# A change to a kernel

A Trainium2 kernel in Tile. Each change is traced through the code before it is run; then its result is given, and at the end why.

## The inputs

From the reference program:

~~~python
kernel_name = 'mk_conv_seq_d2_conv_nchw64_a5f704'
~~~

The reference program's inputs, by name, type and shape:

~~~text
x: float32 [8, 64, 64, 64]
L0_conv_wq: float32 [64, 64]
L0_conv_bq: float32 [64]
L0_conv_wk: float32 [64, 64]
L0_conv_bk: float32 [64]
L0_conv_wv: float32 [64, 64]
L0_conv_bv: float32 [64]
L1_conv_move1: float32 [1, 64, 1, 1]
L1_conv_w1: float32 [64, 64, 1, 1]
L1_conv_cb1: float32 [64]
L1_conv_gamma1: float32 [64]
L1_conv_beta1: float32 [64]
L1_conv_rm1: float32 [64]
L1_conv_rv1: float32 [64]
L1_conv_move3: float32 [1, 64, 1, 1]
L1_conv_w3: float32 [64, 64, 3, 3]
L1_conv_cb3: float32 [64]
L1_conv_gamma3: float32 [64]
L1_conv_beta3: float32 [64]
L1_conv_rm3: float32 [64]
L1_conv_rv3: float32 [64]
L1_conv_move5: float32 [1, 64, 1, 1]
L1_conv_w5: float32 [64, 64, 5, 5]
L1_conv_cb5: float32 [64]
L1_conv_gamma5: float32 [64]
L1_conv_beta5: float32 [64]
L1_conv_rm5: float32 [64]
L1_conv_rv5: float32 [64]
L1_conv_gw: float32 [64, 16]
L1_conv_gb: float32 [64]
~~~

## The kernel

This version passes the check below.

~~~python
from contextlib import ExitStack
import concourse.bass as bass
import concourse.tile as tile
from concourse import mybir
from concourse._compat import with_exitstack
from concourse.masks import make_identity
F32 = mybir.dt.float32
BF16 = mybir.dt.bfloat16
I32 = mybir.dt.int32
AF = mybir.ActivationFunctionType
ALU = mybir.AluOpType
AX = mybir.AxisListType
PSUM = bass.MemoryType.PSUM
P = 128
C = 64
HH = 64
N = HH * HH
KS = (1, 3, 5)
QB = 512
NQ = N // QB
NK = N // P
ROWS = QB // HH
H = C
BN_EPS = 1e-5
TAPS = [[(r, m) for r in range(k) for m in range((k + 1) // 2)] for k in KS]
N_PAIRS = sum(len(t) for t in TAPS)
LOW, HIGH = 1e-20, 1e20
@with_exitstack
def conv_seq_kernel(ctx, tc, x, wq, wk, wv, vecs, w1, w3, w5, wt2, gw, out):
    nc = tc.nc
    n_pairs = x.shape[0] * x.shape[1] // P
    xf = x.rearrange("b c h w -> (b c) (h w)")
    of = out.rearrange("b c h w -> (b c) (h w)")
    img = [slice(0, C), slice(C, P)]
    cp = ctx.enter_context(tc.tile_pool(name="const", bufs=1))
    xp = ctx.enter_context(tc.tile_pool(name="xp", bufs=2))
    bp = ctx.enter_context(tc.tile_pool(name="blocks", bufs=10))
    ep = ctx.enter_context(tc.tile_pool(name="ep", bufs=4))
    fp = ctx.enter_context(tc.tile_pool(name="fp", bufs=1))
    sm = ctx.enter_context(tc.tile_pool(name="small", bufs=2))
    ps_s = ctx.enter_context(tc.tile_pool(name="ps_s", bufs=2, space=PSUM))
    ps_a = ctx.enter_context(tc.tile_pool(name="ps_a", bufs=1, space=PSUM))
    ps_m = ctx.enter_context(tc.tile_pool(name="ps_m", bufs=2, space=PSUM))
    def m_tile(name):
        return ps_m.tile([P, QB], F32, tag="m", name=name)
    def load_x(name, rows):
        xt = xp.tile([P, N], F32, tag="x", name=f"x_{name}")
        for c in range(4):
            nc.sync.dma_start(out=xt[:, bass.ts(c, N // 4)], in_=xf[rows, bass.ts(c, N // 4)])
        return xt
    wq_s = cp.tile([P, P], F32, tag="wq", name="wq_s")
    wk_s = cp.tile([P, P], F32, tag="wk", name="wk_s")
    wv_s = cp.tile([P, P], F32, tag="wv", name="wv_s")
    gw_s = cp.tile([P, P], F32, tag="gw", name="gw_s")
    vec = cp.tile([P, 21], F32, tag="vec", name="vec")
    for t, src in ((wq_s, wq), (wk_s, wk), (vec, vecs), (wv_s, wv)):
        nc.scalar.dma_start(out=t, in_=src)
    w_all = xp.tile([P, 35 * C], F32, tag="x", name="w_all")
    w_two = xp.tile([P, N_PAIRS, 2, C], F32, tag="v", name="w_two")
    xt = load_x("0", slice(0, P))
    taps = [slice(0, C), slice(C, 10 * C), slice(10 * C, 35 * C)]
    for n in (2, 1, 0):
        for h in range(2):
            nc.sync.dma_start(
                out=w_all[img[h], taps[n]], in_=(w1, w3, w5)[n].rearrange("o i a b -> o (i a b)")
            )
    nc.sync.dma_start(out=w_two, in_=wt2)
    nc.sync.dma_start(out=gw_s, in_=gw)
    move, cb, gamma = vec[:, 0:3], vec[:, 3:6], vec[:, 6:9]
    beta, rm, rv = vec[:, 9:12], vec[:, 12:15], vec[:, 15:18]
    bq_s, bv_s, gb_s = vec[:, 18:19], vec[:, 19:20], vec[:, 20:21]
    ones = cp.tile([P, P], F32, tag="ones", name="ones")
    nc.vector.memset(ones, 1.0)
    ident = cp.tile([P, P], F32, tag="ident", name="ident")
    make_identity(nc, ident)
    wu = cp.tile([P, P], F32, tag="wu", name="wu")
    nc.gpsimd.memset(wu, 0.0)
    fit = cp.tile([P, 2, n_pairs * (NQ + 1)], F32, tag="fit", name="fit")
    lim = cp.tile([P, 2], F32, tag="lim", name="lim")
    nc.vector.memset(lim[:, 0:1], -LOW)
    nc.vector.memset(lim[:, 1:2], HIGH)
    wt = [cp.tile([P, len(tp), 2, C], BF16, tag=f"wt{n}", name=f"wt{n}") for n, tp in enumerate(TAPS)]
    for t in wt:
        nc.gpsimd.memset(t, 0.0)
    pads = [k // 2 for k in KS]
    sy = [None] + [
        cp.tile([P, 2, HH + k - 1, HH + k - 1], BF16, tag=f"s{k}", name=f"s{k}") for k in KS[1:]
    ]
    for t, pad in zip(sy[1:], pads[1:]):
        nc.gpsimd.memset(t[:, :, 0:pad, :], 0.0)
        nc.gpsimd.memset(t[:, :, HH + pad :, :], 0.0)
        nc.gpsimd.memset(t[:, :, pad : HH + pad, 0:pad], 0.0)
        nc.gpsimd.memset(t[:, :, pad : HH + pad, HH + pad :], 0.0)
    mm = cp.tile([P, P], F32, tag="mm", name="mm")
    kb = cp.tile([P, 1], F32, tag="kb", name="kb")
    bv2 = cp.tile([P, 1], F32, tag="bv2", name="bv2")
    ngb = cp.tile([P, 1], F32, tag="ngb", name="ngb")
    inv = cp.tile([P, 3], F32, tag="inv", name="inv")
    def projections():
        t = m_tile("mm_p")
        nc.tensor.matmul(t[:, 0:P], wq_s, wk_s, start=True, stop=True)
        nc.tensor.matmul(t[:, P : P + 1], wk_s, bq_s, start=True, stop=True)
        nc.vector.tensor_copy(mm, t[:, 0:P])
        nc.vector.tensor_copy(kb, t[:, P : P + 1])
        nc.vector.tensor_scalar(bv2, bv_s, 2.0, None, ALU.mult)
        nc.vector.tensor_scalar(ngb, gb_s, -1.0, None, ALU.mult)
        nc.vector.tensor_scalar(inv, rv, BN_EPS, None, ALU.add)
        nc.scalar.activation(inv, inv, AF.Sqrt)
    sf = cp.tile([P, 3], F32, tag="sf", name="sf")
    nm = cp.tile([P, 3], F32, tag="nm", name="nm")
    def weight_mean(n):
        one = slice(n, n + 1)
        nc.vector.tensor_reduce(nm[:, one], w_all[:, taps[n]], AX.X, ALU.add, negate=True)
        nc.vector.tensor_scalar(nm[:, one], nm[:, one], 1.0 / (C * KS[n] ** 2), None, ALU.mult)
    def weight_scale(n):
        one = slice(n, n + 1)
        nc.vector.tensor_reduce(
            sf[:, one], w_all[:, taps[n]], AX.X, ALU.add, apply_absolute_value=True
        )
        nc.vector.tensor_scalar(sf[:, one], sf[:, one], 1.0 / (C * KS[n] ** 2), None, ALU.mult)
    scale = cp.tile([P, 3], F32, tag="scale", name="scale")
    sh3 = cp.tile([P, 3], F32, tag="sh3", name="sh3")
    shift = cp.tile([P, 1], F32, tag="shift", name="shift")
    def norms():
        nc.vector.reciprocal(inv, inv)
        nc.vector.tensor_tensor(inv, inv, gamma, ALU.mult)
        nc.vector.tensor_tensor(scale, inv, sf, ALU.mult)
        nc.vector.tensor_tensor(sh3, cb, rm, ALU.subtract)
        nc.vector.tensor_tensor(sh3, sh3, inv, ALU.mult)
        nc.vector.tensor_tensor(sh3, sh3, beta, ALU.add)
        nc.vector.tensor_reduce(shift, sh3, AX.X, ALU.add)
    first_of = [0, len(TAPS[0]), len(TAPS[0]) + len(TAPS[1]), N_PAIRS]
    diag = cp.tile([C, 3, C], F32, tag="diag", name="diag")
    nmb = cp.tile([P, 3, C], F32, tag="nmb", name="nmb")
    def mean_rows():
        for n in range(3):
            nc.vector.tensor_scalar(diag[:, n, :], ident[0:C, 0:C], nm[0:C, n : n + 1], None, ALU.mult)
    def mean_rows_out():
        pm = m_tile("nmb_p")
        nc.tensor.matmul(
            pm[:, 0 : 3 * C], ones[0:C, :], diag.rearrange("p n c -> p (n c)"), start=True, stop=True
        )
        nc.vector.tensor_copy(nmb, pm[:, 0 : 3 * C].rearrange("p (n c) -> p n c", c=C))
    def centre(n):
        ws = w_two[:, first_of[n] : first_of[n + 1]].rearrange("p t b c -> p (t b) c")
        nc.vector.tensor_tensor(
            ws, ws, nmb[:, n : n + 1, :].broadcast_to([P, 2 * len(TAPS[n]), C]), ALU.add
        )
    def weight_signs(n):
        k, h = KS[n], KS[n] // 2
        ws = w_two[:, first_of[n] : first_of[n + 1]].rearrange("p (r m) b c -> p r m b c", r=k)
        wn = wt[n].rearrange("p (r m) b c -> p r m b c", r=k)
        if h:
            nc.scalar.activation(
                wn[:, :, 0:h].rearrange("p r m b c -> p r (m b c)"),
                ws[:, :, 0:h].rearrange("p r m b c -> p r (m b c)"),
                AF.Sign,
            )
        for b in range(2):
            nc.scalar.activation(wn[img[b], :, h, b, :], ws[img[b], :, h, b, :], AF.Sign)
    class Pair:
        def __init__(self, name, xt):
            self.name, self.x = name, xt
            self.xs = sm.tile([P, 4], F32, tag="xs", name=f"xs_{name}")
            self.q, self.x2, self.s, self.y1, self.z, self.acc = {}, {}, {}, {}, {}, {}
            self.es, self.r = {}, {}
        def tile(self, pool, tag, i, shape=(P, QB), dtype=F32):
            return pool.tile(list(shape), dtype, tag=tag, name=f"{tag}_{self.name}_{i}")
        def mean_part(self, c):
            nc.vector.tensor_reduce(self.xs[:, c : c + 1], self.x[:, bass.ts(c, N // 4)], AX.X, ALU.add)
        def mean_scores(self):
            self.pm = m_tile(f"pm_{self.name}")
            for c in range(4):
                nc.tensor.matmul(
                    self.pm[:, 0:1], mm, self.xs[:, c : c + 1], start=(c == 0), stop=(c == 3)
                )
        def mean_scores_out(self):
            self.mx = self.tile(sm, "mx", 0, (P, 1))
            nc.vector.tensor_scalar(self.mx, self.pm[:, 0:1], 1.0 / N, None, ALU.mult)
        def value_weights(self):
            self.v = self.tile(xp, "v", 0, (P, NK, P))
            wx = self.wx = self.tile(sm, "wx", 0, (P, C + 1))
            for b in range(2):
                nc.vector.tensor_copy(wx[img[b], 0:C], wv_s[img[b], img[b]])
            nc.vector.tensor_tensor(wx[:, C : C + 1], self.mx, kb, ALU.add)
        def values(self, g, unary=True):
            pv = ps_s.tile([P, 2, QB], F32, tag="s", name=f"pv_{self.name}_{g}")
            w = C + 1
            for i in range(4):
                for h in range(2):
                    for b in range(2):
                        nc.tensor.matmul(
                            pv[img[h], b, i * w : (i + 1) * w],
                            self.x[img[b], bass.ds((4 * g + i) * P + h * H, H)],
                            self.wx[img[b], :],
                            start=True,
                            stop=True,
                        )
            pvv = pv[:, :, 0 : 4 * w].rearrange("p b (t c) -> p b t c", c=w)
            nc.scalar.copy(
                self.v[:, 4 * g : 4 * g + 4, :].rearrange("p t (b c) -> p b t c", b=2),
                pvv[:, :, :, 0:C],
            )
            if unary:
                if g == 0:
                    self.eu = self.tile(sm, "eu", 0, (P, 2, NK))
                nc.scalar.activation(
                    self.eu[:, :, 4 * g : 4 * g + 4], pvv[:, :, :, C], AF.Exp
                )
        def unary_part(self, g):
            t = self.tile(sm, "cl", g)
            tv = t.rearrange("p (t b c) -> p b t c", b=2, c=C)
            nc.vector.tensor_tensor(
                tv,
                self.v[:, 4 * g : 4 * g + 4, :].rearrange("p t (b c) -> p b t c", b=2),
                self.eu[:, :, 4 * g : 4 * g + 4].unsqueeze(3).broadcast_to([P, 2, 4, C]),
                ALU.mult,
            )
            if g == 0:
                self.vu = t
            else:
                if g == 1:
                    old, self.vu = self.vu, self.tile(fp, "vu", 0)
                else:
                    old = self.vu
                nc.vector.tensor_tensor(self.vu, old, t, ALU.add)
        def unary_sum(self):
            su = self.tile(sm, "su2", 0, (P, 2))
            nc.vector.tensor_reduce(su, self.eu, AX.X, ALU.add)
            self.eub = self.tile(sm, "cl", "s")[:, 0:P]
            for b in range(2):
                nc.vector.tensor_scalar(self.eub[:, img[b]], ones[:, 0:C], su[:, b : b + 1], None, ALU.mult)
        def unary_end(self):
            po = self.po = m_tile(f"po_{self.name}")
            for t in range(4):
                nc.tensor.matmul(
                    po[:, 0:1], self.vu[:, bass.ts(t, P)], ones[:, 0:1], start=(t == 0), stop=(t == 3)
                )
            nc.tensor.matmul(po[:, 1:2], self.eub, ones[:, 0:1], start=True, stop=True)
        def unary_out(self):
            su = self.tile(sm, "su", 0, (P, 1))
            nc.vector.reciprocal(su, self.po[:, 1:2])
            self.check(su, n_pairs * NQ + int(self.name))
            self.ou = self.tile(sm, "ou", 0, (P, 1))
            nc.vector.scalar_tensor_tensor(self.ou, self.po[:, 0:1], su, bv2, ALU.mult, ALU.add)
        def shifted_unary(self):
            u = self.tile(sm, "u", 0, (P, 1))
            nc.vector.tensor_tensor(u, self.mx, kb, ALU.add)
            for b in range(2):
                nc.vector.tensor_scalar(wu[img[b], img[b]], ones[img[b], 0:C], u[img[b]], None, ALU.mult)
            us = self.tile(sm, "us", 0, (P, NQ))
            ux = self.tile(sm, "ux", 0, (P, NQ))
            um = self.tile(sm, "um", 0, (P, NQ))
            def logits(nb, again):
                pu = m_tile(f"pu_{self.name}_{nb}_{again}")
                nc.tensor.matmul(pu, wu, self.x[:, bass.ts(nb, QB)], start=True, stop=True)
                return pu
            for nb in range(NQ):
                nc.vector.tensor_reduce(um[:, nb : nb + 1], logits(nb, 0), AX.X, ALU.max)
            top = self.tile(sm, "top", 0, (P, 1))
            nc.vector.tensor_reduce(top, um, AX.X, ALU.max, negate=True)
            for nb in range(NQ):
                one = slice(nb, nb + 1)
                eu = self.tile(sm, "cl", f"e{nb}")
                nc.scalar.activation(eu, logits(nb, 1), AF.Exp, bias=top, accum_out=us[:, one])
                nc.vector.scalar_tensor_tensor(
                    eu, eu, 1.0, self.x[:, bass.ts(nb, QB)], ALU.mult, ALU.mult, accum_out=ux[:, one]
                )
            su = self.tile(sm, "su", 1, (P, 1))
            xu = self.tile(sm, "xu", 0, (P, 1))
            nc.vector.tensor_reduce(su, us, AX.X, ALU.add)
            nc.vector.tensor_reduce(xu, ux, AX.X, ALU.add)
            nc.vector.reciprocal(su, su)
            nc.vector.tensor_tensor(xu, xu, su, ALU.mult)
            po = m_tile(f"pw_{self.name}")
            nc.tensor.matmul(po[:, 0:1], wv_s, xu, start=True, stop=True)
            self.ou = self.tile(sm, "ou", 0, (P, 1))
            nc.vector.tensor_tensor(self.ou, po[:, 0:1], bv2, ALU.add)
        def check(self, r, i):
            w = r.shape[-1]
            for side in range(2):
                junk = self.tile(sm, "ck", f"{i}_{side}", dtype=BF16)
                nc.scalar.activation(
                    junk[:, 0:w],
                    r,
                    AF.Sign,
                    bias=lim[:, side : side + 1],
                    scale=1.0 - 2.0 * side,
                    accum_out=fit[:, side, i : i + 1],
                )
        def queries(self, qb):
            self.pq = m_tile(f"pq_{self.name}_{qb}")
            nc.tensor.matmul(self.pq, mm, self.x[:, bass.ts(qb, QB)], start=True, stop=True)
        def queries_out(self, qb):
            self.q[qb] = self.tile(sm, "q", qb)
            nc.vector.tensor_scalar(self.q[qb], self.pq, self.mx, None, ALU.subtract)
        def scores(self, qb, j, neg=None):
            ps = ps_s.tile([P, 2, QB], F32, tag="s", name=f"ps_{self.name}_{qb}_{j}")
            for h in range(2):
                for b in range(2):
                    nc.tensor.matmul(
                        ps[img[h], b, :],
                        self.x[img[b], bass.ds(j * P + h * H, H)],
                        self.q[qb][img[b], :],
                        start=True,
                        stop=neg is None,
                    )
            if neg is not None:
                for b in range(2):
                    nc.tensor.matmul(ps[:, b, :], ones[img[b], :], neg[img[b], :], start=False, stop=True)
            e = ep.tile([P, 2, QB], F32, tag="e", name=f"e_{self.name}_{qb}_{j}")
            nc.scalar.activation(e, ps, AF.Exp, scale=1.0 / 8.0)
            return e
        def weighted(self, qb, j, e):
            if j == 0:
                self.acc[qb] = ps_a.tile([P, 2, QB], F32, tag="acc", name=f"acc_{self.name}_{qb}")
            for b in range(2):
                for h in range(2):
                    nc.tensor.matmul(
                        self.acc[qb][img[b], h, :],
                        self.v[img[h], j, img[b]],
                        e[img[h], b, :],
                        start=(j == 0),
                        stop=(j == NK - 1),
                    )
        def summed(self, qb, j, e):
            if j == 0:
                self.first = e
            elif j == 1:
                self.es[qb] = self.tile(sm, "es", qb, (P, 2, QB))
                nc.vector.tensor_tensor(self.es[qb], self.first, e, ALU.add)
            else:
                nc.vector.tensor_tensor(self.es[qb], self.es[qb], e, ALU.add)
        def weighted_out(self, qb):
            acc = self.acc[qb]
            self.acc[qb] = self.tile(fp, "o", qb, (P, 2, QB))
            nc.scalar.copy(self.acc[qb], acc)
        def sums(self, qb):
            self.sums_p = m_tile(f"su_{self.name}_{qb}")
            es = self.es.pop(qb)
            for b in range(2):
                nc.tensor.matmul(self.sums_p[img[b], :], ones[:, 0:C], es[:, b, :], start=True, stop=True)
        def reciprocals(self, qb, part):
            if part == 0:
                self.r[qb] = self.tile(fp, "r", qb)
            c = bass.ts(part, P)
            nc.vector.reciprocal(self.r[qb][:, c], self.sums_p[:, c])
        def added(self, qb):
            self.x2[qb] = self.tile(bp, "x2", qb)
            nc.vector.tensor_tensor(self.x2[qb], self.acc[qb][:, 0, :], self.acc[qb][:, 1, :], ALU.add)
        def finish(self, qb, cols=slice(0, QB)):
            x2 = self.x2[qb][:, cols]
            nc.vector.tensor_tensor(x2, x2, self.r[qb][:, cols], ALU.mult)
            nc.vector.scalar_tensor_tensor(
                x2, x2, self.ou, self.x[:, bass.ts(qb, QB)][:, cols], ALU.add, ALU.add
            )
        def check_block(self, qb):
            self.check(self.r[qb], int(self.name) * NQ + qb)
        def signs(self, qb):
            self.y1[qb] = sm.tile([P, QB], BF16, tag="y1", bufs=4, name=f"y1_{self.name}_{qb}")
            nc.scalar.activation(self.y1[qb], self.x2[qb], AF.Sign, bias=move[:, 0:1])
        def signs_wide(self, qb, n, b, r0=0, r1=ROWS):
            pad, w = pads[n], HH + KS[n] - 1
            rows = slice(qb * ROWS + r0 + pad, qb * ROWS + r1 + pad)
            flat = sy[n].rearrange("p b h w -> p b (h w)")
            a, z = rows.start * w, rows.stop * w
            nc.scalar.activation(
                sy[n][img[b], b, rows, pad : pad + HH],
                self.x2[qb][img[b], r0 * HH : r1 * HH].rearrange("p (h w) -> p h w", w=HH),
                AF.Sign,
                bias=move[img[b], n : n + 1],
            )
            nc.sync.dma_start(out=flat[img[1 - b], b, a - 1 : z - 1], in_=flat[img[b], b, a:z])
        def conv(self, qb, n, z):
            self.z[n] = z
            for b in range(2):
                if n == 0:
                    nc.tensor.matmul(z[img[b], :], wt[0][:, 0, b, :], self.y1[qb], start=True, stop=True)
            if n == 0:
                return
            for i, (r, m) in enumerate(TAPS[n]):
                for b in range(2):
                    nc.tensor.matmul(
                        z[img[b], :].rearrange("p (h w) -> p h w", w=HH),
                        wt[n][:, i, b, :],
                        sy[n][:, b, bass.ds(qb * ROWS + r, ROWS), 2 * m : 2 * m + HH],
                        start=(i == 0),
                        stop=(i == len(TAPS[n]) - 1),
                    )
        def convs(self, qb, pool, tag):
            self.conv(qb, 0, m_tile(f"z0_{self.name}_{qb}"))
            z = pool.tile([P, 2, QB], F32, tag=tag, name=f"z_{self.name}_{qb}")
            self.conv(qb, 1, z[:, 0, :])
            self.conv(qb, 2, z[:, 1, :])
            for n in range(3):
                self.conv_out(qb, n)
        def conv_out(self, qb, n):
            if n == 0:
                self.s[qb] = self.tile(bp, "sb", qb)
                nc.scalar.activation(self.s[qb], self.z[0], AF.Identity, bias=shift, scale=scale[:, 0:1])
                if qb == 0:
                    self.gap = self.tile(sm, "gap", 0, (P, NQ))
                return
            gap = dict(accum_out=self.gap[:, qb : qb + 1]) if n == 2 else {}
            nc.vector.scalar_tensor_tensor(
                self.s[qb], self.z[n], scale[:, n : n + 1], self.s[qb], ALU.mult, ALU.add, **gap
            )
        def gate_mean(self):
            self.ga = self.tile(sm, "ga", 0, (P, 1))
            nc.vector.tensor_reduce(self.ga, self.gap, AX.X, ALU.add)
        def gate(self):
            pg = m_tile(f"pg_{self.name}")
            nc.tensor.matmul(pg[:, 0:1], gw_s, self.ga, start=True, stop=True)
            self.gt = self.tile(sm, "gt", 0, (P, 1))
            nc.scalar.activation(self.gt, pg[:, 0:1], AF.Exp, bias=ngb, scale=-1.0 / N)
            nc.vector.tensor_scalar(self.gt, self.gt, 1.0, None, ALU.add)
            nc.vector.reciprocal(self.gt, self.gt)
        def store(self, qb, rows):
            s = self.s.pop(qb)
            nc.vector.scalar_tensor_tensor(s, s, self.gt, self.x2.pop(qb), ALU.mult, ALU.add)
            nc.sync.dma_start(out=of[rows, bass.ts(qb, QB)], in_=s)
    def rows_of(pr):
        return slice(pr * P, (pr + 1) * P)
    def attend(pairs):
        pending = None
        n_blocks = n_pairs * NQ
        def block(g):
            return pairs[g // NQ], g % NQ
        def plan(g):
            at = {}
            def put(i, f, *a):
                at.setdefault(i, []).append((f, a))
            pr, qb = divmod(g, NQ)
            def nx():
                return pairs[pr + 1]
            if g >= 1:
                p, b = block(g - 1)
                put(0, p.weighted_out, b)
            if qb == 3 and pr >= 1:
                put(0, pairs[pr - 1].gate)
            if qb == 4 and pr + 1 < n_pairs:
                put(0, lambda: nx().mean_scores())
                put(0, lambda: nx().mean_scores_out())
                put(1, lambda: nx().value_weights())
            if qb == 0 and pr >= 1 or g == 1:
                put(0, pairs[g // NQ].unary_end)
                put(2, pairs[g // NQ].unary_out)
            if g == 2:
                put(0, mean_rows_out)
            if g + 1 < n_blocks:
                if qb < NQ - 1:
                    put(0, pairs[pr].queries, qb + 1)
                    put(0, pairs[pr].queries_out, qb + 1)
                else:
                    put(0, lambda: nx().queries(0))
                    put(0, lambda: nx().queries_out(0))
            if g >= 3:
                put(0, block(g - 3)[0].convs, block(g - 3)[1], ps_a, "acc")
            if g >= 1:
                put(0, p.sums, b)
                for part in range(4):
                    put(4 + 2 * part, p.reciprocals, b, part)
                put(12, p.added, b)
                put(14, p.finish, b)
                for i in range(4):
                    put(17 + i, p.signs_wide, b, 2 - i // 2, i % 2)
                put(21, p.signs, b)
                put(23, p.check_block, b)
            if qb == 2 and pr >= 1:
                put(20, pairs[pr - 1].gate_mean)
            if qb == 3 and pr >= 1:
                for i in range(NQ):
                    put(3 + 3 * i, pairs[pr - 1].store, i, rows_of(pr - 1))
            if g == 0:
                for i in range(NQ):
                    put(max(4 * i - 1, 0), pairs[0].values, i)
                    put(4 * i + 1, pairs[0].unary_part, i)
                put(31, pairs[0].unary_sum)
                for i, n in enumerate((2, 1, 0)):
                    put(8 + 8 * i, weight_mean, n)
                    put(12 + 8 * i, weight_scale, n)
            if g == 1:
                put(10, norms)
                put(11, mean_rows)
            if g == 2:
                for n in range(3):
                    put(12 + 5 * n, centre, n)
                    put(14 + 5 * n, weight_signs, n)
            if pr + 1 < n_pairs:
                if qb == 2:
                    def begin():
                        pairs[pr + 1] = Pair(str(pr + 1), load_x(str(pr + 1), rows_of(pr + 1)))
                    put(1, begin)
                if qb == 3:
                    for c in range(4):
                        put(14 + 4 * c, lambda c=c: nx().mean_part(c))
                if qb >= 4:
                    for h in range(2):
                        i = 2 * (qb - 4) + h
                        put(14 + 8 * h, lambda i=i: nx().values(i))
                        put(17 + 8 * h, lambda i=i: nx().unary_part(i))
                    if qb == NQ - 1:
                        put(28, lambda: nx().unary_sum())
            if g == n_blocks - 1:
                put(26, lambda: pairs[-1].convs(NQ - 3, ps_s, "s"))
            return at
        for g in range(n_blocks):
            pr, qb = divmod(g, NQ)
            at = plan(g)
            p = pairs[pr]
            for j in range(NK):
                new = (p, qb, j, p.scores(qb, j))
                if pending is not None:
                    pending[0].weighted(*pending[1:])
                    pending[0].summed(*pending[1:])
                for f, a in at.pop(j, ()):
                    f(*a)
                pending = new
            assert not at, at.keys()
        pending[0].weighted(*pending[1:])
        pending[0].summed(*pending[1:])
        p, b = pairs[-1], NQ - 1
        p.weighted_out(b)
        p.sums(b)
        p.added(b)
        half = ROWS // 2
        for h in range(2):
            for part in (2 * h, 2 * h + 1):
                p.reciprocals(b, part)
            p.finish(b, bass.ts(h, QB // 2))
            for n in (2, 1):
                for i in range(2):
                    p.signs_wide(b, n, i, h * half, (h + 1) * half)
        p.signs(b)
        p.check_block(b)
        p.convs(b - 1, ps_a, "acc")
        p.convs(b, ps_s, "s")
        p.gate_mean()
        p.gate()
        for i in range(NQ):
            p.store(i, rows_of(n_pairs - 1))
    with tc.manual_schedule():
        projections()
        first = Pair("0", xt)
        for c in range(4):
            first.mean_part(c)
        first.mean_scores()
        first.mean_scores_out()
        first.queries(0)
        first.queries_out(0)
        first.value_weights()
        attend([first] + [None] * (n_pairs - 1))
    nb_ = sm.tile([P, 1], F32, tag="nb", name="nb")
    nc.vector.tensor_reduce(nb_, fit, AX.XY, ALU.add)
    nc.vector.tensor_scalar(nb_, nb_, 2.0 * n_pairs * (NQ * QB + 1), None, ALU.is_equal)
    pb = m_tile("pb")
    nc.tensor.matmul(pb[:, 0:1], ones, nb_, start=True, stop=True)
    good = sm.tile([P, 1], I32, tag="good", name="good")
    nc.vector.tensor_copy(good, pb[:, 0:1])
    n_good = nc.values_load(good[0:1, 0:1])
    with tc.If(n_good < P):
        neg = sm.tile([P, QB], F32, tag="neg", bufs=1, name="neg")
        nc.vector.memset(neg, 0.0)
        with tc.For_i(0, n_pairs * P, P) as row:
            rows = bass.ds(row, P)
            p = Pair("g", load_x("g", rows))
            for c in range(4):
                p.mean_part(c)
            p.mean_scores()
            p.mean_scores_out()
            p.value_weights()
            p.shifted_unary()
            for g in range(NQ):
                p.values(g, unary=False)
            for qb in range(NQ):
                p.queries(qb)
                p.queries_out(qb)
                for h in range(QB // P):
                    part = sm.tile([P, 2, NQ], F32, tag="part", name=f"part_{qb}_{h}")
                    for kb_ in range(NQ):
                        ps = ps_s.tile([P, 2, QB], F32, tag="s", name=f"px_{qb}_{h}_{kb_}")
                        for b in range(2):
                            nc.tensor.matmul(
                                ps[:, b, :],
                                p.q[qb][img[b], bass.ts(h, P)],
                                p.x[img[b], bass.ts(kb_, QB)],
                                start=True,
                                stop=True,
                            )
                        nc.vector.tensor_reduce(part[:, :, kb_], ps, AX.X, ALU.max)
                    nm = sm.tile([P, 2], F32, tag="nmx", name=f"nmx_{qb}_{h}")
                    nc.vector.tensor_reduce(nm, part, AX.X, ALU.max, negate=True)
                    pn = m_tile(f"pn_{qb}_{h}")
                    for b in range(2):
                        nc.tensor.matmul(
                            pn[C * b : C * b + 1, 0:P], nm[:, b : b + 1], ident, start=True, stop=True
                        )
                        nc.vector.tensor_copy(
                            neg[C * b : C * b + 1, bass.ts(h, P)], pn[C * b : C * b + 1, 0:P]
                        )
                for j in range(NK):
                    e = p.scores(qb, j, neg)
                    p.weighted(qb, j, e)
                    p.summed(qb, j, e)
                p.weighted_out(qb)
                p.sums(qb)
                for part in range(4):
                    p.reciprocals(qb, part)
                p.added(qb)
                p.finish(qb)
            for qb in range(NQ):
                for n in (1, 2):
                    for b in range(2):
                        p.signs_wide(qb, n, b)
            for qb in range(NQ):
                p.signs(qb)
                p.convs(qb, ps_a, "acc")
            p.gate_mean()
            p.gate()
            for qb in range(NQ):
                p.store(qb, rows)
def kernel(**inputs):
    import numpy as np
    import concourse.bacc as bacc
    from concourse.bass_utils import run_bass_kernel_spmd
    def twice(w):
        a, b = w.shape
        z = np.zeros((2 * a, 2 * b), w.dtype)
        z[:a, :b] = w
        z[a:, b:] = w
        return z
    def conv(name):
        return np.asarray(inputs["L1_conv_" + name])
    lin = {n: np.asarray(inputs["L0_conv_" + n]) for n in ("wq", "wk", "wv", "bq", "bv")}
    groups = 4
    cg = C // groups
    order = np.arange(C).reshape(cg, groups).T.reshape(C)
    gw, gb = conv("gw"), conv("gb")
    gate_w = np.zeros((C, C), gw.dtype)
    for new, old in enumerate(order):
        g = old // cg
        gate_w[g * cg : (g + 1) * cg, new] = gw[old]
    cols = [conv(f"{n}{k}").reshape(C) for n in ("move", "cb", "gamma", "beta", "rm", "rv") for k in KS]
    cols += [lin["bq"], lin["bv"], gb[order]]
    vecs = np.stack(cols, axis=1)
    taps2 = np.zeros((2, C, N_PAIRS, 2, C), lin["wq"].dtype)
    t = 0
    for n, k in enumerate(KS):
        w = conv(f"w{k}").transpose(2, 3, 1, 0)
        for r, m in TAPS[n]:
            for b in range(2):
                for s in range(2):
                    if 2 * m + s < k:
                        taps2[s ^ b, :, t, b] = w[r, 2 * m + s]
            t += 1
    taps2 = taps2.reshape(P, N_PAIRS, 2, C)
    arrays = {
        "x": np.asarray(inputs["x"]),
        "wq": twice(lin["wq"]),
        "wk": twice(lin["wk"]),
        "wv": twice(lin["wv"].T),
        "vecs": np.concatenate([vecs, vecs], axis=0),
        "w1": conv("w1"),
        "w3": conv("w3"),
        "w5": conv("w5"),
        "wt2": taps2,
        "gw": twice(gate_w),
    }
    arrays = {f"in_{n}": np.ascontiguousarray(a) for n, a in arrays.items()}
    nc = bacc.Bacc("TRN2", target_bir_lowering=False, num_devices=1)
    args = [
        nc.dram_tensor(n, a.shape, mybir.dt.from_np(a.dtype), kind="ExternalInput").ap()
        for n, a in arrays.items()
    ]
    res = nc.dram_tensor("out", arrays["in_x"].shape, F32, kind="ExternalOutput").ap()
    with tile.TileContext(nc) as tc:
        conv_seq_kernel(tc, *args, res)
    r = run_bass_kernel_spmd(nc, [arrays], core_ids=[0])
    return r.results[0]["out"]
~~~

## The check

Each version is built for the chip and then run in the instruction-level simulator with its race detector on. The run must end, and the outputs must be finite and agree with the reference within bounds. A version can fail by a data race, a semaphore race, a deadlock, NaN or inf, wrong values, a read of memory that it has not written, or a refusal by the build. The simulator fills memory that was never written with NaN and refuses most reads of bytes that still belong to an earlier tile. Tile gives a tile its slot at its first write; tiles of one tag take their slots in the order in which the code first writes them, while other ready work may be reordered; a deadlock over slots is found when the kernel is built.

## Change 1, to the kernel above

~~~diff
--- before.py
+++ after.py
@@ -22,11 +22,11 @@
 ROWS = QB // HH
 H = C
 BN_EPS = 1e-5
-TAPS = [[(r, m) for r in range(k) for m in range((k + 1) // 2)] for k in KS]
-N_PAIRS = sum(len(t) for t in TAPS)
+TAPS = [[(r, c) for r in range(k) for c in range(k)] for k in KS]
+FIRST = [0, 1, 10, 35]
 LOW, HIGH = 1e-20, 1e20
 @with_exitstack
-def conv_seq_kernel(ctx, tc, x, wq, wk, wv, vecs, w1, w3, w5, wt2, gw, out):
+def conv_seq_kernel(ctx, tc, x, wq, wk, wv, vecs, w1, w3, w5, wtap, gw, out):
     nc = tc.nc
     n_pairs = x.shape[0] * x.shape[1] // P
     xf = x.rearrange("b c h w -> (b c) (h w)")
@@ -56,7 +56,7 @@
     for t, src in ((wq_s, wq), (wk_s, wk), (vec, vecs), (wv_s, wv)):
         nc.scalar.dma_start(out=t, in_=src)
     w_all = xp.tile([P, 35 * C], F32, tag="x", name="w_all")
-    w_two = xp.tile([P, N_PAIRS, 2, C], F32, tag="v", name="w_two")
+    w_tap = xp.tile([P, FIRST[3], C], F32, tag="v", name="w_tap")
     xt = load_x("0", slice(0, P))
     taps = [slice(0, C), slice(C, 10 * C), slice(10 * C, 35 * C)]
     for n in (2, 1, 0):
@@ -64,7 +64,8 @@
             nc.sync.dma_start(
                 out=w_all[img[h], taps[n]], in_=(w1, w3, w5)[n].rearrange("o i a b -> o (i a b)")
             )
-    nc.sync.dma_start(out=w_two, in_=wt2)
+    for h in range(2):
+        nc.sync.dma_start(out=w_tap[img[h]], in_=wtap)
     nc.sync.dma_start(out=gw_s, in_=gw)
     move, cb, gamma = vec[:, 0:3], vec[:, 3:6], vec[:, 6:9]
     beta, rm, rv = vec[:, 9:12], vec[:, 12:15], vec[:, 15:18]
@@ -79,9 +80,7 @@
     lim = cp.tile([P, 2], F32, tag="lim", name="lim")
     nc.vector.memset(lim[:, 0:1], -LOW)
     nc.vector.memset(lim[:, 1:2], HIGH)
-    wt = [cp.tile([P, len(tp), 2, C], BF16, tag=f"wt{n}", name=f"wt{n}") for n, tp in enumerate(TAPS)]
-    for t in wt:
-        nc.gpsimd.memset(t, 0.0)
+    wt = cp.tile([P, FIRST[3], C], BF16, tag="wt", name="wt")
     pads = [k // 2 for k in KS]
     sy = [None] + [
         cp.tile([P, 2, HH + k - 1, HH + k - 1], BF16, tag=f"s{k}", name=f"s{k}") for k in KS[1:]
@@ -129,7 +128,6 @@
         nc.vector.tensor_tensor(sh3, sh3, inv, ALU.mult)
         nc.vector.tensor_tensor(sh3, sh3, beta, ALU.add)
         nc.vector.tensor_reduce(shift, sh3, AX.X, ALU.add)
-    first_of = [0, len(TAPS[0]), len(TAPS[0]) + len(TAPS[1]), N_PAIRS]
     diag = cp.tile([C, 3, C], F32, tag="diag", name="diag")
     nmb = cp.tile([P, 3, C], F32, tag="nmb", name="nmb")
     def mean_rows():
@@ -142,22 +140,14 @@
         )
         nc.vector.tensor_copy(nmb, pm[:, 0 : 3 * C].rearrange("p (n c) -> p n c", c=C))
     def centre(n):
-        ws = w_two[:, first_of[n] : first_of[n + 1]].rearrange("p t b c -> p (t b) c")
+        ws = w_tap[:, FIRST[n] : FIRST[n + 1], :]
         nc.vector.tensor_tensor(
-            ws, ws, nmb[:, n : n + 1, :].broadcast_to([P, 2 * len(TAPS[n]), C]), ALU.add
+            ws, ws, nmb[:, n : n + 1, :].broadcast_to([P, len(TAPS[n]), C]), ALU.add
         )
     def weight_signs(n):
-        k, h = KS[n], KS[n] // 2
-        ws = w_two[:, first_of[n] : first_of[n + 1]].rearrange("p (r m) b c -> p r m b c", r=k)
-        wn = wt[n].rearrange("p (r m) b c -> p r m b c", r=k)
-        if h:
-            nc.scalar.activation(
-                wn[:, :, 0:h].rearrange("p r m b c -> p r (m b c)"),
-                ws[:, :, 0:h].rearrange("p r m b c -> p r (m b c)"),
-                AF.Sign,
-            )
-        for b in range(2):
-            nc.scalar.activation(wn[img[b], :, h, b, :], ws[img[b], :, h, b, :], AF.Sign)
+        nc.scalar.activation(
+            wt[:, FIRST[n] : FIRST[n + 1], :], w_tap[:, FIRST[n] : FIRST[n + 1], :], AF.Sign
+        )
     class Pair:
         def __init__(self, name, xt):
             self.name, self.x = name, xt
@@ -177,6 +167,8 @@
         def mean_scores_out(self):
             self.mx = self.tile(sm, "mx", 0, (P, 1))
             nc.vector.tensor_scalar(self.mx, self.pm[:, 0:1], 1.0 / N, None, ALU.mult)
+            self.nmx = self.tile(sm, "nmx", 0, (P, 1))
+            nc.vector.tensor_scalar(self.nmx, self.pm[:, 0:1], -1.0 / N, None, ALU.mult)
         def value_weights(self):
             self.v = self.tile(xp, "v", 0, (P, NK, P))
             wx = self.wx = self.tile(sm, "wx", 0, (P, C + 1))
@@ -288,12 +280,20 @@
                     scale=1.0 - 2.0 * side,
                     accum_out=fit[:, side, i : i + 1],
                 )
-        def queries(self, qb):
-            self.pq = m_tile(f"pq_{self.name}_{qb}")
-            nc.tensor.matmul(self.pq, mm, self.x[:, bass.ts(qb, QB)], start=True, stop=True)
+        def query_tiles(self, qb):
+            self.pq = [m_tile(f"pq{b}_{self.name}_{qb}") for b in range(2)]
+        def queries(self, qb, b):
+            nc.tensor.matmul(
+                self.pq[b][img[b], :],
+                mm[img[b], img[b]],
+                self.x[img[b], bass.ts(qb, QB)],
+                start=True,
+                stop=True,
+            )
         def queries_out(self, qb):
-            self.q[qb] = self.tile(sm, "q", qb)
-            nc.vector.tensor_scalar(self.q[qb], self.pq, self.mx, None, ALU.subtract)
+            q = self.q[qb] = self.tile(sm, "q", qb)
+            nc.vector.tensor_scalar(q[img[0]], self.pq[0][img[0]], self.mx[img[0]], None, ALU.subtract)
+            nc.scalar.activation(q[img[1]], self.pq[1][img[1]], AF.Identity, bias=self.nmx[img[1]])
         def scores(self, qb, j, neg=None):
             ps = ps_s.tile([P, 2, QB], F32, tag="s", name=f"ps_{self.name}_{qb}_{j}")
             for h in range(2):
@@ -370,41 +370,38 @@
                 AF.Sign,
                 bias=move[img[b], n : n + 1],
             )
-            nc.sync.dma_start(out=flat[img[1 - b], b, a - 1 : z - 1], in_=flat[img[b], b, a:z])
-        def conv(self, qb, n, z):
-            self.z[n] = z
+            nc.sync.dma_start(out=flat[img[1 - b], b, a:z], in_=flat[img[b], b, a:z])
+        def conv_tap(self, qb, b, h, n, i, first, last):
+            if n == 0:
+                data = self.y1[qb][img[h], :].rearrange("p (h w) -> p h w", w=HH)
+            else:
+                r, c = TAPS[n][i]
+                data = sy[n][img[h], b, bass.ds(qb * ROWS + r, ROWS), c : c + HH]
+            nc.tensor.matmul(
+                self.z[qb][n][h][img[b], :].rearrange("p (h w) -> p h w", w=HH),
+                wt[img[h], FIRST[n] + i, :],
+                data,
+                start=first,
+                stop=last,
+            )
+        def convs_out(self, qb):
+            z = self.z.pop(qb)
+            s = self.s[qb]
+            for n in (1, 2):
+                for h in range(2):
+                    gap = dict(accum_out=self.gap[:, qb : qb + 1]) if (n, h) == (2, 1) else {}
+                    nc.vector.scalar_tensor_tensor(
+                        s, z[n][h], scale[:, n : n + 1], s, ALU.mult, ALU.add, **gap
+                    )
+        def conv_first_out(self, qb):
+            z = self.z[qb]
+            s = self.s[qb] = self.tile(bp, "sb", qb)
             for b in range(2):
-                if n == 0:
-                    nc.tensor.matmul(z[img[b], :], wt[0][:, 0, b, :], self.y1[qb], start=True, stop=True)
-            if n == 0:
-                return
-            for i, (r, m) in enumerate(TAPS[n]):
-                for b in range(2):
-                    nc.tensor.matmul(
-                        z[img[b], :].rearrange("p (h w) -> p h w", w=HH),
-                        wt[n][:, i, b, :],
-                        sy[n][:, b, bass.ds(qb * ROWS + r, ROWS), 2 * m : 2 * m + HH],
-                        start=(i == 0),
-                        stop=(i == len(TAPS[n]) - 1),
-                    )
-        def convs(self, qb, pool, tag):
-            self.conv(qb, 0, m_tile(f"z0_{self.name}_{qb}"))
-            z = pool.tile([P, 2, QB], F32, tag=tag, name=f"z_{self.name}_{qb}")
-            self.conv(qb, 1, z[:, 0, :])
-            self.conv(qb, 2, z[:, 1, :])
-            for n in range(3):
-                self.conv_out(qb, n)
-        def conv_out(self, qb, n):
-            if n == 0:
-                self.s[qb] = self.tile(bp, "sb", qb)
-                nc.scalar.activation(self.s[qb], self.z[0], AF.Identity, bias=shift, scale=scale[:, 0:1])
-                if qb == 0:
-                    self.gap = self.tile(sm, "gap", 0, (P, NQ))
-                return
-            gap = dict(accum_out=self.gap[:, qb : qb + 1]) if n == 2 else {}
-            nc.vector.scalar_tensor_tensor(
-                self.s[qb], self.z[n], scale[:, n : n + 1], self.s[qb], ALU.mult, ALU.add, **gap
-            )
+                nc.scalar.activation(
+                    s[img[b]], z[0][b][img[b]], AF.Identity, bias=shift[img[b]], scale=scale[img[b], 0:1]
+                )
+            if qb == 0:
+                self.gap = self.tile(sm, "gap", 0, (P, NQ))
         def gate_mean(self):
             self.ga = self.tile(sm, "ga", 0, (P, 1))
             nc.vector.tensor_reduce(self.ga, self.gap, AX.X, ALU.add)
@@ -419,6 +416,62 @@
             s = self.s.pop(qb)
             nc.vector.scalar_tensor_tensor(s, s, self.gt, self.x2.pop(qb), ALU.mult, ALU.add)
             nc.sync.dma_start(out=of[rows, bass.ts(qb, QB)], in_=s)
+    def mix(q, c, two1, two2):
+        own, copy = [], []
+        if q is not None:
+            q[0].query_tiles(q[1])
+            own += ["q", None, None, None]
+        if c is not None:
+            p, qb = c
+            t5 = [(2, i) for i in range(25)]
+            t3 = [(1, i) for i in range(9)]
+            n_own = 10 if q is not None else 12
+            early = 7 - len(own) if q is not None else 6
+            if two1 is misc_banks:
+                own += [(0, 0)] + t5[0:n_own] + t3[0:4]
+                copy += t5[n_own:] + t3[4:]
+            else:
+                own += t5[0:early] + t3[0:4] + [(0, 0)] + t5[early:n_own]
+                t5 = t5[n_own:]
+                copy += t5[0:7] + t3[4:] + t5[7:]
+            p.z[qb] = {}
+            new = {0: misc_banks, 1: two1, 2: two2}
+        done, total = {}, {}
+        for half, seq in ((0, own), (1, copy)):
+            for t in seq:
+                if t not in ("q", None):
+                    total[half, t[0]] = total.get((half, t[0]), 0) + 1
+        for at in range(max(len(own), len(copy))):
+            for half, seq in ((0, own), (1, copy)):
+                t = seq[at] if at < len(seq) else None
+                if t is None:
+                    continue
+                for b in range(2):
+                    if t == "q":
+                        q[0].queries(q[1], b)
+                        continue
+                    n, i = t
+                    if n not in p.z[qb]:
+                        p.z[qb][n] = new[n](f"z{n}_{p.name}_{qb}")
+                    k = done.get((half, n, b), 0)
+                    done[half, n, b] = k + 1
+                    p.conv_tap(
+                        qb, b, b if half == 0 else 1 - b, n, i, k == 0, k + 1 == total[half, n]
+                    )
+            if q is not None and at == 3:
+                q[0].queries_out(q[1])
+            if own[at : at + 1] == [(0, 0)]:
+                p.conv_first_out(qb)
+        if c is not None:
+            p.convs_out(qb)
+    def banks(pool, tag):
+        def two(name):
+            t = pool.tile([P, 2, QB], F32, tag=tag, name=name)
+            return [t[:, 0, :], t[:, 1, :]]
+        return two
+    acc_banks, score_banks = banks(ps_a, "acc"), banks(ps_s, "s")
+    def misc_banks(name):
+        return [m_tile(f"{name}_{h}") for h in range(2)]
     def rows_of(pr):
         return slice(pr * P, (pr + 1) * P)
     def attend(pairs):
@@ -447,15 +500,10 @@
                 put(2, pairs[g // NQ].unary_out)
             if g == 2:
                 put(0, mean_rows_out)
-            if g + 1 < n_blocks:
-                if qb < NQ - 1:
-                    put(0, pairs[pr].queries, qb + 1)
-                    put(0, pairs[pr].queries_out, qb + 1)
-                else:
-                    put(0, lambda: nx().queries(0))
-                    put(0, lambda: nx().queries_out(0))
-            if g >= 3:
-                put(0, block(g - 3)[0].convs, block(g - 3)[1], ps_a, "acc")
+            def both():
+                q = block(g + 1) if g + 1 < n_blocks else None
+                mix(q, block(g - 3) if g >= 3 else None, acc_banks, score_banks)
+            put(0, both)
             if g >= 1:
                 put(0, p.sums, b)
                 for part in range(4):
@@ -502,7 +550,7 @@
                     if qb == NQ - 1:
                         put(28, lambda: nx().unary_sum())
             if g == n_blocks - 1:
-                put(26, lambda: pairs[-1].convs(NQ - 3, ps_s, "s"))
+                put(26, mix, None, block(n_blocks - 3), misc_banks, score_banks)
             return at
         for g in range(n_blocks):
             pr, qb = divmod(g, NQ)
@@ -533,8 +581,8 @@
                     p.signs_wide(b, n, i, h * half, (h + 1) * half)
         p.signs(b)
         p.check_block(b)
-        p.convs(b - 1, ps_a, "acc")
-        p.convs(b, ps_s, "s")
+        mix(None, (p, b - 1), acc_banks, score_banks)
+        mix(None, (p, b), score_banks, acc_banks)
         p.gate_mean()
         p.gate()
         for i in range(NQ):
@@ -546,8 +594,7 @@
             first.mean_part(c)
         first.mean_scores()
         first.mean_scores_out()
-        first.queries(0)
-        first.queries_out(0)
+        mix((first, 0), None, None, None)
         first.value_weights()
         attend([first] + [None] * (n_pairs - 1))
     nb_ = sm.tile([P, 1], F32, tag="nb", name="nb")
@@ -573,8 +620,7 @@
             for g in range(NQ):
                 p.values(g, unary=False)
             for qb in range(NQ):
-                p.queries(qb)
-                p.queries_out(qb)
+                mix((p, qb), None, None, None)
                 for h in range(QB // P):
                     part = sm.tile([P, 2, NQ], F32, tag="part", name=f"part_{qb}_{h}")
                     for kb_ in range(NQ):
@@ -614,7 +660,7 @@
                         p.signs_wide(qb, n, b)
             for qb in range(NQ):
                 p.signs(qb)
-                p.convs(qb, ps_a, "acc")
+                mix(None, (p, qb), acc_banks, score_banks)
             p.gate_mean()
             p.gate()
             for qb in range(NQ):
@@ -643,17 +689,9 @@
     cols = [conv(f"{n}{k}").reshape(C) for n in ("move", "cb", "gamma", "beta", "rm", "rv") for k in KS]
     cols += [lin["bq"], lin["bv"], gb[order]]
     vecs = np.stack(cols, axis=1)
-    taps2 = np.zeros((2, C, N_PAIRS, 2, C), lin["wq"].dtype)
-    t = 0
-    for n, k in enumerate(KS):
-        w = conv(f"w{k}").transpose(2, 3, 1, 0)
-        for r, m in TAPS[n]:
-            for b in range(2):
-                for s in range(2):
-                    if 2 * m + s < k:
-                        taps2[s ^ b, :, t, b] = w[r, 2 * m + s]
-            t += 1
-    taps2 = taps2.reshape(P, N_PAIRS, 2, C)
+    wtap = np.concatenate(
+        [conv(f"w{k}").transpose(1, 2, 3, 0).reshape(C, k * k, C) for k in KS], axis=1
+    )
     arrays = {
         "x": np.asarray(inputs["x"]),
         "wq": twice(lin["wq"]),
@@ -663,7 +701,7 @@
         "w1": conv("w1"),
         "w3": conv("w3"),
         "w5": conv("w5"),
-        "wt2": taps2,
+        "wtap": wtap,
         "gw": twice(gate_w),
     }
     arrays = {f"in_{n}": np.ascontiguousarray(a) for n, a in arrays.items()}
~~~

### Trace

1. Hunks in order.
- `TAPS` becomes single taps (r, c); `FIRST = [0, 1, 10, 35]`.
- `w_two` becomes `w_tap` [P, 35, C] (pool `xp`, tag "v"), loaded into both halves from `wtap`.
- One `wt` [P, 35, C] bf16; its memsets go.
- `centre`, `weight_signs` act on `FIRST[n]:FIRST[n+1]`.
- New `self.nmx`, pool `sm`, tag "nmx".
- `queries` writes two "m" tiles; `queries_out` splits over VectorE and ScalarE.
- The `signs_wide` copy loses its one-column shift.
- `conv_tap`, `convs_out`, `conv_first_out` use `self.z[qb][n][h]`.
- `mix` interleaves queries and taps over tags "m" (2 slots, 1 bank), "s" (2 slots, 2 banks), "acc" (1 slot, 2 banks).
- Call sites, fallback branch and host `wtap` follow.

2. Weights. `transpose(1, 2, 3, 0)` gives (i, a, b, o); tap r·k+c matches `TAPS`, and 1+9+25 = 35 = `FIRST[3]`. `nmb` carries the mean of output channel o on the free index, which is the last dim of `w_tap`. At g = 2, `weight_signs` at j = 14, 19, 24 writes taps 0:1, 1:10, 10:35 on all 128 partitions; the first `conv_tap` comes at g = 3, j = 0. The removed memsets covered only holes of the paired layout, and none remains.

3. Sign images. `flat[img[1 - b], b, a:z]` copies whole padded rows, side pads included, which the memsets zeroed on all partitions. Top and bottom pads are memset for both halves and both b. Block g−3 needs rows of block g−2 as halo; those are written at g−1, j = 17..20, before `both` at g, j = 0. At the last g, `put(26, mix, ...)` takes block 5, whose halo from block 6 is written at j = 17..20. Every read of `sy[n][img[h], b, ...]` has a writer.

4. Lists with q and c both set: `own` starts as ["q", None, None, None], `early` = 3, `n_own` = 10. `own` = q, three gaps, t5[0:3] at 4..6, t3[0:4] at 7..10, (0,0) at 11, t5[3:10] at 12..18. `copy` = t5[10:17] at 0..6, t3[4:9] at 7..11, t5[17:25] at 12..19. Taps: 10+15 = 25, 4+5 = 9. With q None and `two1` not `misc_banks`: `early` = 6, t5[0:6], t3[0:4] at 6..9, (0,0) at 10, t5[6:12]; `copy` holds t5[12:19], t3[4:], t5[19:]. Complete again.

5. Banks. h = b in half 0 and 1−b in half 1, output `z[n][h][img[b]]`. Bank h receives only matmuls whose operands start at `img[h]`, so each bank has one row tile. The Trainium skill, "PSUM — Partial Sum Buffer", states that different row tiles may not write one bank at once, while groups in different quadrants of a bank are independent. Bank 0 holds (half 0, b 0) on partitions 0..63 and (half 1, b 1) on 64..127: disjoint quadrants, each with its own `start` through `done[half, n, b]`. Both banks are fully written for n = 1, 2, and `convs_out` adds both. For n = 0 only `z[0][b][img[b]]` is written and only that is read. `pq[b][img[b]]` follows the same pattern; `mm` is block diagonal because `twice` makes `wq`, `wk` so.

6. Tag "m", steady trip (g = 3). First writes: pq0, pq1 (at 0), z0_0, z0_1 (at 11), then `sums_p`. `queries_out` at `at == 3` reads both pq tiles before z0 is written; `conv_first_out` reads z0 before `sums`. Previous `sums_p` is read by j = 10 of the prior block. At g = 1, `unary_end` writes `po` at j = 0, before `both`, and `unary_out` reads it at j = 2. Is there a free slot?

7. g = 1, j = 0 in traced order: `weighted_out`, `unary_end` (po takes slot A), `both` with q = block 2, c None: `queries(.., 0)` writes pq0 (slot B), `queries(.., 1)` writes pq1, which needs a third slot. pq0 is released after `queries_out`; po after `unary_out` at j = 2. The passing code held po plus one pq, then `sums_p` took the pq slot after `queries_out`; the change raises the demand to three tiles before any release.

8. Can either slot be freed? With c None, `own` has length 4, so `at` reaches 3 and `queries_out` is traced after both matmuls. Its first line, `nc.vector.tensor_scalar(q[img[0]], self.pq[0][img[0]], ...)`, is the only reader of pq0. It depends on `self.mx`, written earlier, and on the pq0 matmul, issued before the pq1 matmul on TensorE. It also needs a "q" slot: q[0] and q[1] hold the two, and q[0] was last read by `scores(0, 31)`, earlier on TensorE. So VectorE reads pq0, slot B is released, and the pq1 matmul proceeds. The suspicion of step 7 is corrected: the wait crosses engines in an order the queues can meet, provided a release traced after the waiting write is accepted; the lines of `manual_schedule` are not printed.

9. After that, `sums` at g = 1 needs a slot: po still holds A until j = 2, pq1 holds B until the ScalarE `Identity` in `queries_out`, traced before `sums`. It depends only on the pq1 matmul and `nmx`. `sums_p` takes B. At j = 2 VectorE reads po, needing nothing later. The same pattern recurs at qb = 0 for pr ≥ 1, where z0_0 also needs a slot at position 11: po holds A, pq1 frees B, z0_0 takes B, and z0_1 needs another. `conv_first_out` reads z0_0 with its b = 0 activation on ScalarE, dependent on the z0_0 matmul, on `shift` and `scale`, written earlier, and on a "sb" slot; B frees, z0_1 takes it, its read frees it for `sums_p`. This chain resolves in queue order but relies on the same late release.

10. The number of pairs is 8 * 64 // 128 = 4. If releases count only in traced order, the pq1 write at g = 1 finds no slot: po's reader stands two j steps later, pq0's reader after the write. Under a schedule that keeps code order, the pq1 matmul is the head instruction and cannot be placed, since both releases follow it. In the passing code every slot wait at g = 1 is met by a reader traced earlier (`queries_out` before `sums`); this change is the first to need a later-traced one.

11. Tags "s" and "acc". At j = 0 `scores(qb, 0)` takes one "s" slot, read by its Exp at once; z2 takes the other; z1 takes "acc" after `weighted_out`. `convs_out` frees both before `weighted(qb, 0)` at j = 1. At j = 26, z2 on "s", then z1 pair on "m" must live until `convs_out`. With `misc_banks`, (0,0) is at 0, read at once; t3 starts in `copy` at 13, so z1_1 and z1_0 take both freed slots. `sums_p` was read by j = 10. Tail calls swap the pools without overlap.

12. Tag "nmx": one tile per pair, 2 slots; in the fallback `nm` shares the tag while `p.nmx` lives, leaving one rotating slot, each `nm` read before the next. Operands of the split activations start on equal partitions.

13. Weighing. Values, banks and initialisation close in steps 2 to 5. The open fault is three live "m" tiles (po, pq0, pq1) on two slots at g = 1, inside `manual_schedule`, with both releases traced after the write that needs one. Queue order could resolve it (step 8), a code-order schedule cannot (step 10). The forecast is a slot deadlock found at build, with a pass as the alternative.

Verdict before the run: it deadlocks (chance of passing: 40 in 100).

### Result

The version passed the check.

## Why change 1 passed

A near version deadlocked:

~~~text
DeadlockException: Deadlock detected!
Tile z00_3_5_16875 (needed by I-16877, InstMatmult from kernel.py::380) is waiting for a slot of tag 'm' of pool 'ps_m' (bufs=2); all of that tag's slots are held by z1_3_5_0_16832, z1_3_5_1_16833.
If the tiles on a line above must be live at the same time, raise bufs= for their tag or give some of them another tag.
  line 705, in kernel: with tile.TileContext(nc) as tc:
~~~

From that version to this one:

~~~diff
--- before.py
+++ after.py
@@ -387,4 +387,13 @@
         def convs_out(self, qb):
             z = self.z.pop(qb)
+            s = self.s[qb]
+            for n in (1, 2):
+                for h in range(2):
+                    gap = dict(accum_out=self.gap[:, qb : qb + 1]) if (n, h) == (2, 1) else {}
+                    nc.vector.scalar_tensor_tensor(
+                        s, z[n][h], scale[:, n : n + 1], s, ALU.mult, ALU.add, **gap
+                    )
+        def conv_first_out(self, qb):
+            z = self.z[qb]
             s = self.s[qb] = self.tile(bp, "sb", qb)
             for b in range(2):
@@ -394,10 +403,4 @@
             if qb == 0:
                 self.gap = self.tile(sm, "gap", 0, (P, NQ))
-            for n in (1, 2):
-                for h in range(2):
-                    gap = dict(accum_out=self.gap[:, qb : qb + 1]) if (n, h) == (2, 1) else {}
-                    nc.vector.scalar_tensor_tensor(
-                        s, z[n][h], scale[:, n : n + 1], s, ALU.mult, ALU.add, **gap
-                    )
         def gate_mean(self):
             self.ga = self.tile(sm, "ga", 0, (P, 1))
@@ -425,9 +428,13 @@
             n_own = 10 if q is not None else 12
             early = 7 - len(own) if q is not None else 6
-            own += t5[0:early] + t3[0:4] + [(0, 0)] + t5[early:n_own]
-            t5 = t5[n_own:]
-            copy += t5[0:7] + t3[4:] + t5[7:]
-            z1, z2 = two1(f"z1_{p.name}_{qb}"), two2(f"z2_{p.name}_{qb}")
-            p.z[qb] = [None, z1, z2]
+            if two1 is misc_banks:
+                own += [(0, 0)] + t5[0:n_own] + t3[0:4]
+                copy += t5[n_own:] + t3[4:]
+            else:
+                own += t5[0:early] + t3[0:4] + [(0, 0)] + t5[early:n_own]
+                t5 = t5[n_own:]
+                copy += t5[0:7] + t3[4:] + t5[7:]
+            p.z[qb] = {}
+            new = {0: misc_banks, 1: two1, 2: two2}
         done, total = {}, {}
         for half, seq in ((0, own), (1, copy)):
@@ -445,6 +452,6 @@
                         continue
                     n, i = t
-                    if n == 0 and b == 0:
-                        p.z[qb][0] = [m_tile(f"z0{h}_{p.name}_{qb}") for h in range(2)]
+                    if n not in p.z[qb]:
+                        p.z[qb][n] = new[n](f"z{n}_{p.name}_{qb}")
                     k = done.get((half, n, b), 0)
                     done[half, n, b] = k + 1
@@ -454,4 +461,6 @@
             if q is not None and at == 3:
                 q[0].queries_out(q[1])
+            if own[at : at + 1] == [(0, 0)]:
+                p.conv_first_out(qb)
         if c is not None:
             p.convs_out(qb)
~~~

The tightest place is tag "m" (`ps_m`, bufs=2) in `put(26, mix, None, block(n_blocks - 3), misc_banks, score_banks)`, where both the z0 pair and the z1 pair come from `misc_banks`.

The rule comes from the check's statement and the message: a tile takes its slot at its first write, and the build deadlocks when the slot holders' readers depend on the waiting write.

In the near version `t3[0:4]` stands at positions 6..9 and `(0, 0)` at 10. So `z1_3_5_0` and `z1_3_5_1` hold both slots when `z00_3_5` asks for one. Their readers in `convs_out` add onto `s`, and `s` is first written from z0. That is a cycle. The build found it, so no program resulted.

This version breaks the cycle. `if two1 is misc_banks: own += [(0, 0)] + t5[0:n_own] + t3[0:4]` writes z0 at position 0. `p.conv_first_out(qb)`, split out of `convs_out`, reads it at once. The z1 pair is first written at position 13, into freed slots.

Three "m" tiles also meet at g = 1 (po, pq0, pq1), without a cycle: the reader of `self.pq[0]` does not need the pq1 matmul. The near version's message names only block 5 of pair 3, so its build likely got past g = 1.

The pass is a simulator result. A chip run is not run.

The trace in hindsight. Step 10 went wrong: "If releases count only in traced order, the pq1 write at g = 1 finds no slot". It assumed that a reader traced after the waiting write cannot free a slot. The check's statement fixes only the order of first writes within a tag and lets other ready work be reordered. Step 8 had already shown that `nc.vector.tensor_scalar(q[img[0]], self.pq[0][img[0]], ...)` needs only earlier work and a free "q" slot, so no cycle exists. Step 13 ranked the assumption above that finding. The body of `manual_schedule` is not printed.

Step 11 reached the real risk and closed it, with one slip. "t3 starts in `copy` at 13, so z1_1 and z1_0" is inexact: `own` reaches t3 at 13 too and goes first, so the order is z1_0, then z1_1.

To carry over. Forecast a deadlock only where every holder's readers do; a reader that merely stands later in the code is no cycle.
